# A change to a kernel

A Trainium2 kernel in Tile for eight cores. Each change is traced through the code before it is run; then its result is given, and at the end why.

## The inputs

From the reference program:

~~~python
kernel_name = 'mk_adj_resnorm_d4_adj_r2_2de0ff'
~~~

The reference program's inputs, by name, type and shape, before any split over the cores:

~~~text
x: bfloat16 [8, 1024, 128]
adj: bfloat16 [1024, 1024]
L0_gnn_W: bfloat16 [128, 128]
L0_gnn_b_lin: bfloat16 [128]
L0_gnn_b: bfloat16 [128]
L1_gnn_W1: bfloat16 [128, 256]
L1_gnn_W2: bfloat16 [256, 512]
L1_gnn_W3: bfloat16 [512, 128]
L2_gnn_W1: bfloat16 [256, 128]
L2_gnn_b1: bfloat16 [256]
L2_gnn_g1: bfloat16 [256]
L2_gnn_be1: bfloat16 [256]
L2_gnn_W2: bfloat16 [128, 256]
L2_gnn_b2: bfloat16 [128]
L2_gnn_g2: bfloat16 [128]
L2_gnn_be2: bfloat16 [128]
L3_gnn_W: bfloat16 [128, 384]
~~~

## The kernel

This version passes the check below. Parts that the changes do not touch are left out, as marked.

~~~python
import numpy as np
import concourse.bass as bass
import concourse.tile as tile
from concourse import mybir
BF = mybir.dt.bfloat16
F = mybir.dt.float32
U32 = mybir.dt.uint32
AF = mybir.ActivationFunctionType
ALU = mybir.AluOpType
AX = mybir.AxisListType
ET = mybir.EngineType
EPS = 1e-5
GROUPS = [list(range(8))]
SAFE = 24414.0 / 2
SHIFT = 25.0
LO, HI = 4.0e-36, 2.0e37
def input_shard_spec():
    return {"x": (("core_a", "core_b", "hbm"), None, None)}
def kernel(tc, ins, outs):
    with tc.manual_schedule(engines={ET.PE, ET.Activation, ET.DVE, ET.Pool, ET.SP}):
        body(tc, ins, outs)
def body(tc, ins, outs):
    nc = tc.nc
    out = outs[0]
    PE, ACT, DVE, POOL = nc.tensor, nc.scalar, nc.vector, nc.gpsimd
    PSUM = bass.MemoryType.PSUM
    pid = POOL.partition_id()
    def mm(o, l, r, start, stop, skip=False):
        return PE.matmul(o, l, r, start=start, stop=stop, skip_group_check=skip)
    def sl(c, w=512):
        return slice(c * w, c * w + w)
    with tc.tile_pool(name="cst", bufs=1) as cst:
        sbg = tc.tile_pool(name="sb0", bufs=1, side="right")
        sb = sbg.__enter__()
        ACT.preload_act_table_set("natural_log_exp_and_others")
        ident = cst.tile([128, 128], BF, name="ident")
        DVE.memset(ident[:], 1.0)
        POOL.affine_select(out=ident[:], in_=ident[:], compare_op=ALU.is_equal, fill=0.0, base=0,
                           pattern=[[-1, 128]], channel_multiplier=1)
        onesf = cst.tile([128, 1], F, name="onesf")
        DVE.memset(onesf[:], 1.0)
        minus = cst.tile([128, 1], F, name="minus")
        DVE.memset(minus[:], -1.0)
        lbias = cst.tile([128, 1], F, name="lbias")
        DVE.memset(lbias[:], -SHIFT)
        nident = cst.tile([128, 128], BF, name="nident")
        POOL.tensor_scalar(nident[:], ident[:], -2.0 ** 60, 0.0, ALU.mult, ALU.add)
        ones = cst.tile([128, 128], BF, name="ones")
        DVE.memset(ones[:], 1.0)
        epst = cst.tile([128, 1], F, name="epst")
        DVE.memset(epst[:], EPS)
        xn = cst.tile([128, 8, 128], BF, name="xn")
        xv = ins["x"][0].rearrange("(p t) c -> p t c", t=8)
        nc.sync.dma_start(out=xn[:, 0:4, :], in_=xv[:, 0:4, :])
        nc.scalar.dma_start(out=xn[:, 4:8, :], in_=xv[:, 4:8, :])
        W0 = cst.tile([128, 128], BF, name="W0")
        nc.scalar.dma_start(out=W0[:], in_=ins["L0_gnn_W"][:, :])
        def col(name, key, k, eng):
            t = cst.tile([128, k], BF, name=name)
            eng.dma_start(out=t[:], in_=ins[key].rearrange("(k p) -> p k", p=128))
            return t
        Aall = cst.tile([128, 8, 1024], BF, name="Aall")
        A = [Aall[:, t, :] for t in range(8)]
# ... lines 64 to 68 left out
        brow = cst.tile([128, 2, 128], BF, name="brow")
        nc.scalar.dma_start(out=brow[:, 0, :], in_=ins["L0_gnn_b_lin"].rearrange("(o c) -> o c", o=1).broadcast_to([128, 128]))
        nc.scalar.dma_start(out=brow[:, 1, :], in_=ins["L0_gnn_b"].rearrange("(o c) -> o c", o=1).broadcast_to([128, 128]))
        W1 = cst.tile([128, 256], BF, name="W1")
        nc.sync.dma_start(out=W1[:], in_=ins["L1_gnn_W1"][:, :])
        W2 = cst.tile([128, 2, 512], BF, name="W2")
        nc.sync.dma_start(out=W2[:], in_=ins["L1_gnn_W2"].rearrange("(k p) h -> p k h", p=128))
        W3 = cst.tile([128, 4, 128], BF, name="W3")
        nc.sync.dma_start(out=W3[:], in_=ins["L1_gnn_W3"].rearrange("(k p) h -> p k h", p=128))
        B1 = cst.tile([128, 2, 128], BF, name="B1")
        nc.sync.dma_start(out=B1[:], in_=ins["L2_gnn_W1"].rearrange("(k p) h -> p k h", p=128))
        B2 = cst.tile([128, 256], BF, name="B2")
        nc.sync.dma_start(out=B2[:], in_=ins["L2_gnn_W2"][:, :])
        WQ = cst.tile([128, 384], BF, name="WQ")
# ... lines 83 to 87 left out
        ATall = cst.tile([128, 8, 1024], BF, name="ATall")
        AT = [ATall[:, m, :] for m in range(8)]
        x1 = cst.tile([128, 8, 128], BF, name="x1")
        x2 = cst.tile([128, 8, 128], BF, name="x2")
        xs = cst.tile([128, 8, 128], BF, name="xs")
        x3 = cst.tile([128, 8, 128], BF, name="x3")
        qT = cst.tile([128, 1024], BF, name="qT")
        kT = cst.tile([128, 1024], BF, name="kT")
        va = cst.tile([128, 8, 4, 33], BF, name="va")
        DVE.memset(va[:, :, :, 32:33], 1.0)
        ha = cst.tile([128, 8, 129], BF, name="ha")
        DVE.memset(ha[:, :, 128:129], 1.0)
        def w8():
            return sb.tile([128, 1024], BF, name="w8", bufs=16)
        def gather(dst, src, name):
            with tc.collective(replica_groups=GROUPS, shared_outs=[dst], sems=1, stream=name) as cc:
                (recv,) = cc.sems
                cc.remote_dma_broadcast_einops(dst, src, remote_sem=recv, repeat="R p f -> S p R f")
                cc.wait_inc(recv, 16, acquire=[dst])
        class LN:
            def __init__(self, T):
                self.T = T
                self.st = sb.tile([128, T, 6], F, name="ln_st", bufs=3)
                self.mv = sb.tile([128, T, 2], F, name="ln_mv", bufs=6)
                self.rs = sb.tile([128, T], F, name="ln_rs", bufs=3)
                self.nm = None
            def stats(self, t, z):
                DVE.bn_stats(self.st[:, t, :], z)
            def aggr(self):
                for t in range(self.T):
                    DVE.bn_aggr(self.mv[:, t, :], self.st[:, t, :])
            def rstd(self, aggr=True):
                if aggr:
                    self.aggr()
                ACT.activation(self.rs[:], self.mv[:, :, 1], AF.Ln, bias=epst[:])
                ACT.activation(self.rs[:], self.rs[:], AF.Exp, scale=-0.5)
            def act_bias(self):
                self.nm = sb.tile([128, self.T], F, name="ln_nm", bufs=3)
                DVE.scalar_tensor_tensor(self.nm[:], self.mv[:, :, 0], -1.0, self.rs[:], ALU.mult, ALU.mult)
            def apply(self, t, z, res, eng):
                if eng is ACT:
                    ACT.activation(res, z, AF.Identity, bias=self.nm[:, t:t + 1], scale=self.rs[:, t:t + 1])
                else:
                    eng.tensor_scalar(res, z, self.mv[:, t, 0:1], self.rs[:, t:t + 1], ALU.subtract, ALU.mult)
        with tc.tile_pool(name="ps", bufs=1, space=PSUM) as ps:
            count = [0]
            def bk(i, shape=(512,), dt=F):
                count[0] += 1
                return ps.tile([128, *shape], dt, name=f"bk{count[0]}", offset=2048 * i)
            def pair(i):
                return [bk(i)[:], bk(i + 1)[:]]
            def warm(n, i):
                p = bk(i, (128,))
                for _ in range(n):
                    mm(p[:], ones[:], ones[:], True, True)
            warm(19, 7)
            xT = sb.tile([128, 8, 128], BF, name="xT")
            hT = sb.tile([128, 8, 128], BF, name="hT")
            hTn = hT[:].rearrange("d t p -> d p t")
            pb = [bk(c, (1024,), BF) for c in range(2)]
            for c in range(2):
                for j in range(4):
                    PE.transpose(pb[c][:, sl(j, 128)], xn[:, 4 * c + j, :], ident[:])
            xTf = xT[:].rearrange("c t p -> c (t p)")
            DVE.tensor_scalar(xTf[:, sl(0)].bitcast(U32), pb[0][:, sl(0)].bitcast(U32), 0, None, ALU.bitwise_or)
            ACT.copy(xTf[:, sl(1)], pb[1][:, sl(0)])
            hTf = hT[:].rearrange("c t p -> c (t p)")
            for c in range(2):
                p = bk(2 + c)
                mm(p[:], W0[:], xTf[:, sl(c)], True, True)
                if c == 0:
                    DVE.tensor_scalar(hTf[:, sl(c)], p[:], blin[:], None, ALU.add)
                else:
                    ACT.activation(hTf[:, sl(c)], p[:], AF.Identity, bias=blin[:])
            for c in range(2):
                p = bk(c)
                for j in range(4):
                    t = 4 * c + j
                    mm(p[:, sl(j, 128)], xT[:, t, :], W0[:], True, True)
                ACT.copy(ha[:, 4 * c:4 * c + 4, 0:128], p[:].rearrange("p (t c) -> p t c", c=128))
            bsum = sb.tile([128, 128], F, name="bsum")
            xb = sb.tile([128, 8, 128], F, name="xb")
            w0 = sb.tile([128, 8, 128], F, name="w0")
            z0 = sb.tile([128, 8, 128], F, name="z")
            Mk = sb.tile([128, 8, 1024], BF, name="Mk")
            hsq = sb.tile([128, 8, 128], F, name="hsq")
            dtmp = sb.tile([128, 8, 128], BF, name="dtmp")
            dA = sb.tile([128, 8], F, name="dA")
            fl = sb.tile([128, 8], F, name="fl")
            loff = sb.tile([128, 8], F, name="loff")
            lsum = sb.tile([128, 8], F, name="lsum")
            rin = sb.tile([128, 8], F, name="rin")
            s1 = sb.tile([128, 8], F, name="s1")
            s2 = sb.tile([128, 8], F, name="s2")
            for c in range(2):
                POOL.tensor_tensor(hsq[:, 4 * c:4 * c + 4, :], hT[:, 4 * c:4 * c + 4, :], hT[:, 4 * c:4 * c + 4, :], ALU.mult)
            def turn_adj(t, eng):
                p = bk(4 + t % 2, (8, 128), BF)
                for m in range(8):
                    PE.transpose(p[:, m, :], A[t][:, m::8], ident[:])
                d = ATall[:, :, sl(t, 128)]
                if eng is ACT:
                    ACT.copy(d, p[:])
                else:
                    DVE.tensor_scalar(d.bitcast(U32), p[:].bitcast(U32), 0, None, ALU.bitwise_or)
            def l0_limit(t, eng):
                eng.tensor_scalar(Mk[:, :, sl(t, 128)], ATall[:, :, sl(t, 128)], 2.0 ** 127, 0.0, ALU.mult, ALU.add)
            def l0_diag(ts):
                for t in ts:
                    POOL.tensor_tensor(dtmp[:, t, :], A[t][:, t::8], ident[:], ALU.mult)
            def l0_self(c):
                cs = slice(4 * c, 4 * c + 4)
                p = bk(7 if c == 0 else 4, (2, 4))
                for j in range(4):
                    mm(p[:, 0, j:j + 1], hsq[:, 4 * c + j, :], onesf[:], True, True)
                for j in range(4):
                    mm(p[:, 1, j:j + 1], dtmp[:, 4 * c + j, :], ones[:, 0:1], True, True)
                DVE.tensor_copy(dA[:, cs], p[:, 1, :])
                DVE.scalar_tensor_tensor(fl[:, cs], p[:, 0, :], -SHIFT, dA[:, cs], ALU.add, ALU.mult)
                ACT.activation(fl[:, cs], fl[:, cs], AF.Exp, scale=-1.0)
            units0 = [(0, 4, 2, m) for m in range(0, 8, 2)] + [(4, 2, 4, m) for m in (0, 4)] + [(6, 2, 4, m) for m in (0, 4)]
            E0, P0, O0 = {}, {}, {}
            def l0_first(n):
                t0, nt, mp, m0 = units0[n]
                w = 128 * nt
                S = bk(2 * (n % 2), (mp, w))
                for i in range(mp):
                    m = m0 + i
                    mine = t0 <= m < t0 + nt
                    bank = 512 // w
                    mm(S[:, i, :], hT[:, m, :], hTf[:, 128 * t0:128 * t0 + w], i % bank == 0, not mine, skip=True)
                    if mine:
                        mm(S[:, i, sl(m - t0, 128)], nident[:], ident[:], False, True, skip=True)
                E0[n] = w8()[:].rearrange("p (i w) -> p i w", i=mp)
                ACT.activation(E0[n], S[:], AF.Exp, bias=lbias[:])
            def l0_mask(n):
                t0, nt, mp, m0 = units0[n]
                w = 128 * nt
                P0[n] = w8()[:].rearrange("p (i w) -> p i w", i=mp)
                DVE.tensor_tensor(P0[n], E0[n], Mk[:, m0:m0 + mp, 128 * t0:128 * t0 + w], ALU.min)
            def l0_second(n):
                t0, nt, mp, m0 = units0[n]
                if m0 == 0:
                    O0[t0] = bk(6, (770,)) if t0 == 0 else bk(4 if t0 == 4 else 5, (258,))
                o = O0[t0]
                for i in range(mp):
                    for j in range(nt):
                        f = 512 * (j // 2) + 129 * (j % 2)
                        mm(o[:, f:f + 129], P0[n][:, i, sl(j, 128)], ha[:, m0 + i, :], m0 + i == 0 and j % 2 == 0, m0 + i == 7, skip=True)
            lns = [LN(4), LN(2), LN(2)]
            def l0_out(t0):
                l = lns[(0, 0, 1, 2)[t0 // 2]]
                nt = l.T
                cs = slice(t0, t0 + nt)
                o = O0[t0]
                for g in range(nt // 2):
                    DVE.tensor_copy(loff[:, t0 + 2 * g:t0 + 2 * g + 2], o[:, 512 * g + 128:512 * g + 258:129])
                DVE.tensor_tensor(lsum[:, cs], loff[:, cs], fl[:, cs], ALU.mult)
                DVE.tensor_tensor(lsum[:, cs], lsum[:, cs], dA[:, cs], ALU.add)
                DVE.reciprocal(rin[:, cs], lsum[:, cs])
                DVE.tensor_tensor(s2[:, cs], rin[:, cs], dA[:, cs], ALU.mult)
                DVE.tensor_tensor(s1[:, cs], rin[:, cs], fl[:, cs], ALU.mult)
                for j in range(nt):
                    DVE.scalar_tensor_tensor(w0[:, t0 + j, :], ha[:, t0 + j, 0:128], s2[:, t0 + j:t0 + j + 1], xb[:, t0 + j, :], ALU.mult, ALU.add)
                yield
                for j in range(nt):
                    f = 512 * (j // 2) + 129 * (j % 2)
                    DVE.scalar_tensor_tensor(z0[:, t0 + j, :], o[:, f:f + 128], s1[:, t0 + j:t0 + j + 1], w0[:, t0 + j, :], ALU.mult, ALU.add)
                    l.stats(j, z0[:, t0 + j, :])
                    if j == 1:
                        yield
                l.rstd()
                if t0 == 0:
                    for j in range(4):
                        l.apply(j, z0[:, j, :], x1[:, j, :], POOL)
                else:
                    l.act_bias()
                    l.apply(0, z0[:, t0, :], x1[:, t0, :], DVE)
                    l.apply(1, z0[:, t0 + 1, :], x1[:, t0 + 1, :], ACT)
            POOL.tensor_tensor(bsum[:], brow[:, 0, :], brow[:, 1, :], ALU.add)
            l0_diag(range(4))
            turn_adj(0, DVE)
            turn_adj(1, ACT)
            l0_limit(0, DVE)
            turn_adj(2, DVE)
            l0_limit(1, POOL)
            l0_first(0)
            turn_adj(3, DVE)
            l0_limit(2, DVE)
            l0_limit(3, DVE)
            for t in range(4):
                POOL.tensor_tensor(xb[:, t, :], xn[:, t, :], bsum[:], ALU.add)
            l0_diag(range(4, 8))
            l0_first(1)
            l0_self(0)
            l0_mask(0)
            def late(t):
                turn_adj(t, DVE)
                l0_limit(t, POOL)
            steps = {2: [lambda: late(4)], 3: [lambda: late(5)], 4: [lambda: late(6)],
                     5: [lambda: late(7), lambda: l0_self(1), lambda: [
                         POOL.tensor_tensor(xb[:, t, :], xn[:, t, :], bsum[:], ALU.add) for t in range(4, 8)]]}
            todo = []
            for i in range(2, 12):
                if i < 8:
                    l0_first(i)
                for step in steps.get(i, ()):
                    step()
                if i < 9:
                    l0_mask(i - 1)
                if i == 9:
                    p2 = pair(6)
                    for m in range(4):
                        for c in range(2):
                            mm(p2[c], x1[:, m, :], AT[m][:, sl(c)], m == 0, False)
                if 0 <= i - 2 < 8:
                    l0_second(i - 2)
                if todo:
                    if next(todo[0], "end") == "end":
                        todo.pop(0)
                if i - 2 in (3, 5, 7):
                    todo.append(l0_out({3: 0, 5: 4, 7: 6}[i - 2]))
            for g in todo:
                for _ in g:
                    pass
            junk = sb.tile([128, 1024], BF, name="junk")
            dsum = sb.tile([128, 8], F, name="dsum")
            both = [sb.tile([128, 1024], F, name="both", bufs=3) for t in range(8)]
            def degrees(ts, eng):
                for t in ts:
                    if eng is ACT:
                        ACT.activation(junk[:], both[t][:], AF.Identity, accum_out=dsum[:, t:t + 1])
                    else:
                        DVE.reduce_sum(dsum[:, t:t + 1], both[t][:], axis=AX.X)
            B1T = cst.tile([128, 256], BF, name="B1T")
            B2T = cst.tile([128, 2, 128], BF, name="B2T")
            def contract(p, lhs, rhs, m0=0):
                for m in range(m0, 6):
                    for c in range(2):
                        mm(p[c], lhs(m), rhs[m][:, sl(c)], m == 0, False)
                for c in range(2):
                    for m in (6, 7):
                        mm(p[c], lhs(m), rhs[m][:, sl(c)], False, m == 7)
            gT = w8()
            contract(p2, lambda m: x1[:, m, :], AT, 4)
            pw = bk(4, (1024,), BF)
            for k in range(2):
                PE.transpose(pw[:, sl(k, 128)], B1[:, k, :], ident[:])
                PE.transpose(pw[:, sl(2 + k, 128)], B2[:, sl(k, 128)], ident[:])
            bd = sb.tile([128, 2, 128], BF, name="bd")
            POOL.memset(bd[:], 0.0)
            for h in range(4):
                POOL.memset(bd[32 * h:32 * h + 32, :, sl(h, 32)], 1.0)
            pg = bk(5, (2, 128))
            for k in range(2):
                mm(pg[:, k, :], WQ[:, sl(k, 128)], WQ[:, sl(k, 128)], True, True)
            ACT.copy(gT[:, sl(0)], p2[0])
            DVE.tensor_copy(gT[:, sl(1)], p2[1])
            G = sb.tile([128, 2, 128], BF, name="G")
            DVE.tensor_tensor(G[:], pg[:], bd[:], ALU.mult)
            h1 = sb.tile([128, 8, 256], BF, name="h1")
            for k in range(4):
# ... lines 350 to 354 left out
                if k % 2 == 0:
                    ACT.activation(o, pk[:], AF.Relu)
                else:
                    DVE.tensor_scalar(o, pk[:], 0.0, None, ALU.max)
            ACT.copy(B1T[:], pw[:, 0:256])
            ACT.copy(B2T[:], pw[:, 256:512].rearrange("p (k c) -> p k c", c=128))
            g2T = [w8() for k in range(2)]
            pg = bk(5, (2, 128))
            for k in range(2):
                mm(pg[:, k, :], G[:, k, :], G[:, 1 - k, :], True, True)
            GG = sb.tile([128, 2, 128], BF, name="GG")
            ACT.copy(GG[:], pg[:])
            X = sb.tile([128, 128], F, name="X")
            tr = sb.tile([128, 1], F, name="tr")
            trb = sb.tile([128, 3], BF, name="trb")
            pts = sb.tile([128, 3], F, name="pts")
            ok = sb.tile([128, 8], F, name="ok")
            chk = sb.tile([128, 1024], BF, name="chk")
            cnt = sb.tile([128, 1], F, name="cnt")
            cnts = sb.tile([128, 8], F, name="cnts")
            cnt1 = sb.tile([128, 1], F, name="cnt1")
            redoi = sb.tile([128, 1], mybir.dt.int32, name="redoi")
            mine = Aall[:, bass.ds(pid, 1), :].rearrange("p o m -> p (o m)")
            POOL.tensor_scalar(chk[:], mine, 0.0, 1.0, ALU.is_equal, ALU.mult)
            POOL.tensor_tensor(chk[:], chk[:], mine, ALU.add)
            ACT.activation(chk[:], chk[:], AF.Square, bias=minus[:], accum_out=cnt[:])
            gather(cnts[:].rearrange("p (r o) -> p r o", o=1), cnt[:], "chk")
            for t in range(8):
                POOL.tensor_tensor(both[t][:], A[t], AT[t], ALU.add)
            def flags():
                DVE.reduce_sum(cnt1[:], cnts[:], axis=AX.X)
                DVE.tensor_scalar(ok[:], loff[:], HI, None, ALU.is_le)
                DVE.scalar_tensor_tensor(ok[:], lsum[:], LO, ok[:], ALU.is_ge, ALU.mult)
                for l, t in zip(lns, (0, 4, 6)):
                    o = ok[:, t:t + l.T]
                    DVE.scalar_tensor_tensor(o, l.mv[:, :, 1], 1.0e30, o, ALU.is_le, ALU.mult)
                DVE.reduce_sum(bad[:], ok[:], axis=AX.X)
                DVE.tensor_scalar(bad[:], bad[:], -1.0, 8.0, ALU.mult, ALU.add)
                DVE.tensor_tensor(trb[:, 1:2], bad[:], cnt1[:], ALU.add)
                DVE.tensor_copy(trb[:, 2:3], cnt1[:])
            good = sb.tile([128, 1], F, name="good")
            bad = sb.tile([128, 1], F, name="bad")
            badi = sb.tile([128, 1], mybir.dt.int32, name="badi")
            WQs = cst.tile([128, 128], BF, name="WQs")
            for k in range(2):
                pg = pair(6 - 2 * k)
                contract(pg, lambda m: h1[:, m, sl(k, 128)], AT)
                if k == 0:
                    px = bk(0, (2, 128))
                    for i in range(2):
                        mm(px[:, i, :], GG[:, 1 - i, :], GG[:, i, :], True, True)
                    ACT.copy(X[:], px[:, 0, :])
                if k == 1:
                    flags()
                if k == 0:
                    DVE.tensor_tensor(X[:], X[:], px[:, 1, :], ALU.mult)
                    DVE.reduce_sum(tr[:], X[:], axis=AX.X)
                    DVE.tensor_copy(trb[:, 0:1], tr[:])
                else:
                    pt = bk(3, (3,))
                    mm(pt[:], ones[:], trb[:], True, True)
                ACT.copy(g2T[k][:, sl(0)], pg[0])
                DVE.tensor_copy(g2T[k][:, sl(1)], pg[1])
            h2T = [w8() for k in range(4)]
            pq = {}
            def w2(q, k):
                for c in range(2):
                    mm(pq[q][c], W2[:, k, sl(q, 128)], g2T[k][:, sl(c)], k == 0, k == 1)
            def relu2(q):
                ACT.activation(h2T[q][:, sl(0)], pq[q][0], AF.Relu)
                DVE.tensor_scalar(h2T[q][:, sl(1)], pq[q][1], 0.0, None, ALU.max)
            pq[0] = pair(0)
            w2(0, 0)
            DVE.tensor_copy(pts[:], pt[:])
            pq[1] = pair(2)
            w2(1, 0)
            w2(0, 1)
            relu2(0)
            degrees((0, 1), ACT)
            w2(1, 1)
            relu2(1)
            degrees((2, 3), DVE)
            DVE.tensor_scalar(good[:], pts[:, 2:3], 0.0, None, ALU.is_equal)
            DVE.scalar_tensor_tensor(good[:], pts[:, 0:1], SAFE, good[:], ALU.is_lt, ALU.mult)
            DVE.tensor_scalar(redoi[:], pts[:, 1:2], 0.0, None, ALU.not_equal)
            DVE.tensor_scalar(bad[:], good[:], -1.0, 1.0, ALU.mult, ALU.add)
            DVE.tensor_copy(badi[:], bad[:])
            DVE.tensor_scalar(WQs[:], WQ[:, 0:128], good[:], None, ALU.mult)
            DVE.tensor_scalar(bad[:], bad[:], 2.0 ** 100, None, ALU.mult)
            DVE.tensor_scalar(va[:, :, :, 32:33], va[:, :, :, 32:33], bad[:], None, ALU.add)
            pq[2] = pair(4)
            w2(2, 0)
            w2(2, 1)
            relu2(2)
            degrees((4,), DVE)
            degrees((5,), ACT)
            pq[3] = pair(6)
            w2(3, 0)
            w2(3, 1)
            relu2(3)
            degrees((6,), DVE)
            degrees((7,), ACT)
            s3 = sb.tile([128, 8, 128], BF, name="s3")
            for c in range(2):
                p = bk(c)
                for q in range(4):
                    for j in range(4):
                        mm(p[:, sl(j, 128)], h2T[q][:, sl(4 * c + j, 128)], W3[:, q, :], q == 0 and j == 0, q == 3, skip=True)
                (ACT.copy if c == 0 else DVE.tensor_copy)(s3[:, 4 * c:4 * c + 4, :].rearrange("p t c -> p (t c)"), p[:])
            deg = sb.tile([128, 8], F, name="deg")
            DVE.scalar_tensor_tensor(deg[:], dsum[:], 1.0, dA[:], ALU.add, ALU.subtract)
            dinv = cst.tile([128, 8], F, name="dinv")
            ACT.activation(dinv[:], deg[:], AF.Ln)
            ACT.activation(dinv[:], dinv[:], AF.Exp, scale=-0.5)
            dhi = sb.tile([128, 8], BF, name="dhi")
            dlo = sb.tile([128, 8], F, name="dlo")
            DVE.tensor_copy(dhi[:], dinv[:])
            DVE.tensor_tensor(dlo[:], dinv[:], dhi[:], ALU.subtract)
            dd = sb.tile([128, 2, 1024], BF, name="dd")
            for t in range(8):
                POOL.tensor_scalar(dd[:, 0, sl(t, 128)], ident[:], dinv[:, t:t + 1], 0.0, ALU.mult, ALU.add)
                POOL.tensor_scalar(dd[:, 1, sl(t, 128)], ident[:], dlo[:, t:t + 1], 0.0, ALU.mult, ALU.add)
            pz = [bk(2 + i, (256,)) for i in range(4)]
            za = [pz[t // 2][:, sl(t % 2, 128)] for t in range(8)]
            for t in range(8):
                mm(za[t], ident[:], x1[:, t, :], t % 2 == 0, False, skip=True)
            for ts, ms in ((range(4), range(4)), (range(4), range(4, 8)), (range(4, 8), range(8))):
                for t in ts:
                    for m in ms:
                        mm(za[t], AT[m][:, sl(t, 128)], s3[:, m, :], False, m == 7, skip=True)
            rd = sb.tile([128, 8], F, name="rd")
            nmd = sb.tile([128, 8], F, name="nmd")
            ls = [LN(4), LN(4)]
            def l1_norm():
                for c in range(2):
# ... lines 490 to 493 left out
                    l.rstd()
                    DVE.tensor_tensor(rd[:, cs], l.rs[:], dinv[:, cs], ALU.mult)
                    DVE.scalar_tensor_tensor(nmd[:, cs], l.mv[:, :, 0], -1.0, rd[:, cs], ALU.mult, ALU.mult)
                    for j in range(2):
                        t = 4 * c + j
                        DVE.tensor_scalar(xs[:, t, :], za[t], l.mv[:, j, 0:1], rd[:, t:t + 1], ALU.subtract, ALU.mult)
                        t += 2
                        ACT.activation(xs[:, t, :], za[t], AF.Identity, bias=nmd[:, t:t + 1], scale=rd[:, t:t + 1])
            redo_flag = nc.values_load(redoi[0:1, 0:1], min_val=0, max_val=1)
            l1_norm()
            def redo():
                sq = Mk
                DVE.tensor_tensor(sq[:], ATall[:], ATall[:], ALU.mult)
                qt = sb.tile([128, 128], BF, name="redo_q")
                sm = sb.tile([128, 16], F, name="redo_s")
                zt = sb.tile([128, 128], F, name="redo_z")
                ex, ext = [sb.tile([128, 1024], BF, name=f"redo{i}") for i in range(2)]
                big = sb.tile([128, 1024], F, name="T", bufs=2)
                with tc.For_i(0, 8, 1) as t:
                    ACT.copy(qt[:], hT[:, bass.ds(t, 1), :].rearrange("d o p -> d (o p)"))
                    S = bk(0, (1024,))
                    for c in range(2):
                        mm(S[:, sl(c)].rearrange("d (p t) -> d p t", t=8), qt[:], hTn[:, sl(c, 64), :], True, True)
                    DVE.tensor_tensor(big[:], S[:], Aall[:, bass.ds(t, 1), :].rearrange("p o m -> p (o m)"), ALU.mult)
                    DVE.tensor_scalar(junk[:], big[:], 0.0, None, ALU.is_equal)
                    DVE.scalar_tensor_tensor(big[:], junk[:], -1.0e16, big[:], ALU.mult, ALU.add)
                    DVE.reduce_max(sm[:, 0:1], big[:], axis=AX.X)
                    DVE.tensor_scalar(sm[:, 1:2], sm[:, 0:1], -1.0, None, ALU.mult)
                    ACT.activation(ex[:], big[:], AF.Exp, bias=sm[:, 1:2])
                    p = bk(6, (1024,), BF)
                    for m in range(8):
                        PE.transpose(p[:, sl(m, 128)], ex[:, m::8], ident[:])
                    ACT.copy(ext[:], p[:])
                    o = bk(7, (129,))
                    for m in range(8):
                        mm(o[:], ext[:, sl(m, 128)], ha[:, m, :], m == 0, m == 7)
                    DVE.reciprocal(sm[:, 2:3], o[:, 128:129])
                    DVE.scalar_tensor_tensor(zt[:], o[:, 0:128], sm[:, 2:3], xb[:, bass.ds(t, 1), :].rearrange("p o c -> p (o c)"), ALU.mult, ALU.add)
                    DVE.bn_stats(sm[:, 4:10], zt[:])
                    DVE.bn_aggr(sm[:, 10:12], sm[:, 4:10])
                    ACT.activation(sm[:, 12:13], sm[:, 11:12], AF.Ln, bias=epst[:])
                    ACT.activation(sm[:, 12:13], sm[:, 12:13], AF.Exp, scale=-0.5)
                    DVE.tensor_scalar(x1[:, bass.ds(t, 1), :].rearrange("p o c -> p (o c)"), zt[:], sm[:, 10:11], sm[:, 12:13], ALU.subtract, ALU.mult)
                S2 = [sq[:, m, :] for m in range(8)]
                p = pair(6)
                contract(p, lambda m: x1[:, m, :], S2)
                for c in range(2):
                    DVE.tensor_copy(gT[:, sl(c)], p[c])
                for k in range(4):
                    p = bk(k % 2)
                    for j in range(2):
                        mm(p[:, sl(j, 256)], gT[:, sl(2 * k + j, 128)], W1[:], True, True)
                    DVE.tensor_scalar(h1[:, 2 * k:2 * k + 2, :].rearrange("p t c -> p (t c)"), p[:], 0.0, None, ALU.max)
                for k in range(2):
                    p = pair(6 * k)
                    contract(p, lambda m: h1[:, m, sl(k, 128)], S2)
                    for c in range(2):
                        DVE.tensor_copy(g2T[k][:, sl(c)], p[c])
                for q in range(4):
                    p = pair(6 * (q % 2))
                    for c in range(2):
                        for k in range(2):
                            mm(p[c], W2[:, k, sl(q, 128)], g2T[k][:, sl(c)], k == 0, k == 1)
                        DVE.tensor_scalar(h2T[q][:, sl(c)], p[c], 0.0, None, ALU.max)
                for c in range(2):
                    p = bk(c)
                    for q in range(4):
                        for j in range(4):
                            mm(p[:, sl(j, 128)], h2T[q][:, sl(4 * c + j, 128)], W3[:, q, :], q == 0 and j == 0, q == 3, skip=True)
                    DVE.tensor_copy(s3[:, 4 * c:4 * c + 4, :].rearrange("p t c -> p (t c)"), p[:])
                for t in range(8):
                    mm(za[t], ident[:], x1[:, t, :], t % 2 == 0, False, skip=True)
                for t in range(8):
                    for m in range(8):
                        mm(za[t], S2[m][:, sl(t, 128)], s3[:, m, :], False, m == 7, skip=True)
                l1_norm()
            with tc.If(redo_flag == 1):
                redo()
            def x2_apply(c, engines):
                ls[c].act_bias()
                for j, e in enumerate(engines):
                    ls[c].apply(j, za[4 * c + j], x2[:, 4 * c + j, :], e)
            x2_apply(0, (DVE, DVE, ACT, ACT))
            agc = w8()
            af = sb.tile([128, 1024], F, name="T", bufs=2)
            ref = sb.tile([128, 1], F, name="ref")
            nref = sb.tile([128, 1], F, name="nref")
            rhl = sb.tile([128, 2], BF, name="rhl")
            dB = sb.tile([128, 1024], F, name="T", bufs=2)
            p2 = pair(0)
            for m in range(4):
                for c in range(2):
                    mm(p2[c], xs[:, m, :], AT[m][:, sl(c)], m == 0, False, skip=True)
            for h in range(2):
                p = bk(6 + h)
                for s in range(2):
                    mm(p[:], ones[:], dd[:, s, sl(h)], s == 0, s == 1)
                ACT.copy(dB[:, sl(h)], p[:])
            for c in range(2):
                for m in range(4, 8):
                    mm(p2[c], xs[:, m, :], AT[m][:, sl(c)], False, False, skip=True)
                for j in range(4):
                    mm(p2[c][:, sl(j, 128)], xs[:, 4 * c + j, :], ident[:], False, j == 3, skip=True)
# ... lines 597 to 615 left out
            wr = sb.tile([128, 2], F, name="wr")
            def batch_stats(tiles, K, tag, shift=None):
                st = sb.tile([128, K, 3], F, name=f"bst{tag}")
                DVE.memset(st[:, :, 0:1], 1.0)
                raw = sb.tile([128, K, 2, 6], F, name=f"braw{tag}")
# ... lines 621 to 629 left out
                al = sb.tile([128, 8, K * 3], F, name=f"ball{tag}")
                gather(al[:], st[:].rearrange("p k s -> p (k s)"), "bn" + tag)
                mv = sb.tile([128, K, 2], F, name=f"bmv{tag}")
                for k in range(K):
                    DVE.bn_aggr(mv[:, k, :], al[:, :, 3 * k:3 * k + 3])
                rs = sb.tile([128, K], F, name=f"brs{tag}")
# ... lines 636 to 639 left out
            sc = sb.tile([128, 2], F, name="sc")
            tb = sb.tile([128, 2], F, name="tb")
# ... lines 642 to 659 left out
            sc2 = sb.tile([128, 1], F, name="sc2")
            tb2 = sb.tile([128, 1], F, name="tb2")
            flag = nc.values_load(badi[0:1, 0:1], min_val=0, max_val=1)
            nm2 = sb.tile([128, 1], F, name="nm2")
# ... lines 664 to 676 left out
            for j in range(4):
                ls[1].stats(j, za[4 + j])
            def x3_apply(c, j, eng):
                ls[c].apply(j, za[4 * c + j], x3[:, 4 * c + j, :], eng)
            ls[0].act_bias()
# ... lines 682 to 686 left out
            def turn_x3(c, i):
                p = bk(i, (1024,), BF)
                for j in range(4):
                    PE.transpose(p[:, sl(j, 128)], x3[:, 4 * c + j, :], ident[:])
                DVE.tensor_scalar(x3T[:, sl(c)].bitcast(U32), p[:, sl(0)].bitcast(U32), 0, None, ALU.bitwise_or)
            def proj(c, i, w, dst, copy):
                p = bk(i)
                mm(p[:], w[:], x3T[:, sl(c)], True, True)
                copy(dst[:, sl(c)], p[:])
            def proj_v(c, i):
                p = bk(i)
                for j in range(4):
                    t = 4 * c + j
                    mm(p[:, sl(j, 128)], x3T[:, sl(t, 128)], WQ[:, 256:384], True, True)
                DVE.tensor_copy(va[:, 4 * c:4 * c + 4, :, 0:32], p[:].rearrange("p (t h d) -> p t h d", t=4, h=4))
# ... lines 702 to 709 left out
            SCALE = float(1.0 / np.sqrt(32.0))
            ov = out.rearrange("b (p t) c -> p b t c", t=8)
            fin = cst.tile([128, 8, 128], BF, name="fin")
# ... lines 713 to 716 left out
            def first(n):
                t0, nt, mp, hp2, m0 = units[n]
                w = 128 * nt
                cols = slice(128 * t0, 128 * t0 + w)
                S = bk(2 * (n % 3), (2, mp, w))
                for i in range(mp):
                    for h in range(2):
                        r = 32 * (2 * hp2 + h)
                        mm(S[:, h, i, :], kT[r:r + 32, sl(m0 + i, 128)], qT[r:r + 32, cols], True, True)
                E = w8()[:].rearrange("p (h i w) -> p h i w", h=2, i=mp)
                ACT.activation(E, S[:], AF.Exp, scale=SCALE)
                Et[n] = E
            def mask(n):
                t0, nt, mp, hp2, m0 = units[n]
                w = 128 * nt
                cols = slice(128 * t0, 128 * t0 + w)
                E = Et[n]
                P = Pt[n] = w8()[:].rearrange("p (h i w) -> p h i w", h=2, i=mp)
                mk = ATall[:, m0:m0 + mp, cols]
                DVE.tensor_tensor(P, E, mk[:, None].broadcast_to([128, 2, mp, w]), ALU.mult)
            def second(n):
                t0, nt, mp, hp2, m0 = units[n]
                P = Pt[n]
                if m0 == 0:
                    acs[t0, hp2] = bk(6 + hp2, (4, 2, 33))
                    if hp2 == 0:
                        z3s[t0] = sb.tile([128, nt, 128], F, name=f"z3_{t0}")
# ... lines 744 to 750 left out
            def finish(t0, nt, hp2):
# ... lines 752 to 754 left out
                ri = sb.tile([128, 4, 2], F, name="ri", bufs=2)
# ... lines 756 to 774 left out
                ev = cst.tile([128, 8, 128 * nt], BF, name=f"ev{t0}")
# ... lines 776 to 778 left out
            x3r = sb.tile([128, 8, 128], F, name="z")
            POOL.tensor_copy(x3r[:], x3[:])
            def careful():
                def wide(i):
                    return sb.tile([128, 1024], BF, name=("P", "PT")[i % 2], bufs=2)
                xc, qc, kc, vc = wide(0), wide(1), wide(0), wide(1)
                pc, tcm = [sb.tile([128, 1024], BF, name=f"careful{i}") for i in range(2)]
                miss = junk
                qt = sb.tile([128, 128], BF, name="careful_q")
                small = sb.tile([128, 4], F, name="careful_s")
                big = sb.tile([128, 1024], F, name="T", bufs=2)
# ... lines 790 to 804 left out
                with tc.For_i(0, 8, 1) as t:
                    DVE.tensor_scalar(miss[:], Aall[:, bass.ds(t, 1), :].rearrange("p o m -> p (o m)"), 0.0, None, ALU.is_equal)
                    ACT.copy(qt[:], qc[:, bass.ds(t * 128, 128)])
                    for h in range(4):
                        r = slice(32 * h, 32 * h + 32)
                        S = bk(4, (1024,))
# ... lines 811 to 860 left out
~~~

## The check

Each version is built for the chip and then run in the instruction-level simulator with its race detector on. The run must end, and the outputs must be finite and agree with the reference within bounds. A version can fail by a data race, a semaphore race, a deadlock, NaN or inf, wrong values, a read of memory that it has not written, or a refusal by the build. The simulator fills memory that was never written with NaN and refuses most reads of bytes that still belong to an earlier tile. Tile gives a tile its slot at its first write; tiles of one tag take their slots in the order in which the code first writes them, while other ready work may be reordered; a deadlock over slots is found when the kernel is built. The race detector takes semaphore waits and drains, with what follows from them, as order. Queue order serves between TensorE's matmuls and transposes, except in the row-tile case below; on another engine it does not order a compute instruction's write after an earlier compute instruction's read, whatever the distance. It also counts as data races, when nothing orders them, two engines on one PSUM bank and 32-partition quadrant, reads included; two matmuls from different row tiles of one tiling mode into one bank and quadrant; and two Pool instructions in which different Q7 cores both read or both write the same 16 partitions, the cores being counted from each operand's start partition. A wait on an engine's compute instruction covers its earlier compute instructions. Most reads of SBUF or PSUM bytes last written under another tensor's name are refused, padding included.

## Change 1, to the kernel above

~~~diff
--- before.py
+++ after.py
@@ -152,19 +152,20 @@
             DVE.tensor_scalar(xTf[:, sl(0)].bitcast(U32), pb[0][:, sl(0)].bitcast(U32), 0, None, ALU.bitwise_or)
             ACT.copy(xTf[:, sl(1)], pb[1][:, sl(0)])
             hTf = hT[:].rearrange("c t p -> c (t p)")
-            for c in range(2):
+            def hx(c):
                 p = bk(2 + c)
                 mm(p[:], W0[:], xTf[:, sl(c)], True, True)
                 if c == 0:
                     DVE.tensor_scalar(hTf[:, sl(c)], p[:], blin[:], None, ALU.add)
                 else:
                     ACT.activation(hTf[:, sl(c)], p[:], AF.Identity, bias=blin[:])
-            for c in range(2):
-                p = bk(c)
-                for j in range(4):
-                    t = 4 * c + j
-                    mm(p[:, sl(j, 128)], xT[:, t, :], W0[:], True, True)
-                ACT.copy(ha[:, 4 * c:4 * c + 4, 0:128], p[:].rearrange("p (t c) -> p t c", c=128))
+            def hnat():
+                for c in range(2):
+                    p = bk(6 + c)
+                    for j in range(4):
+                        t = 4 * c + j
+                        mm(p[:, sl(j, 128)], xT[:, t, :], W0[:], True, True)
+                    ACT.copy(ha[:, 4 * c:4 * c + 4, 0:128], p[:].rearrange("p (t c) -> p t c", c=128))
             bsum = sb.tile([128, 128], F, name="bsum")
             xb = sb.tile([128, 8, 128], F, name="xb")
             w0 = sb.tile([128, 8, 128], F, name="w0")
@@ -179,12 +180,17 @@
             rin = sb.tile([128, 8], F, name="rin")
             s1 = sb.tile([128, 8], F, name="s1")
             s2 = sb.tile([128, 8], F, name="s2")
-            for c in range(2):
+            def l0_square(c):
                 POOL.tensor_tensor(hsq[:, 4 * c:4 * c + 4, :], hT[:, 4 * c:4 * c + 4, :], hT[:, 4 * c:4 * c + 4, :], ALU.mult)
+            turned = {}
             def turn_adj(t, eng):
-                p = bk(4 + t % 2, (8, 128), BF)
+                p = turned[t] = bk(4 + t % 2, (8, 128), BF)
                 for m in range(8):
                     PE.transpose(p[:, m, :], A[t][:, m::8], ident[:])
+                if eng is not None:
+                    evac(t, eng)
+            def evac(t, eng):
+                p = turned[t]
                 d = ATall[:, :, sl(t, 128)]
                 if eng is ACT:
                     ACT.copy(d, p[:])
@@ -202,6 +208,7 @@
                     mm(p[:, 0, j:j + 1], hsq[:, 4 * c + j, :], onesf[:], True, True)
                 for j in range(4):
                     mm(p[:, 1, j:j + 1], dtmp[:, 4 * c + j, :], ones[:, 0:1], True, True)
+                yield
                 DVE.tensor_copy(dA[:, cs], p[:, 1, :])
                 DVE.scalar_tensor_tensor(fl[:, cs], p[:, 0, :], -SHIFT, dA[:, cs], ALU.add, ALU.mult)
                 ACT.activation(fl[:, cs], fl[:, cs], AF.Exp, scale=-1.0)
@@ -247,6 +254,7 @@
                 DVE.reciprocal(rin[:, cs], lsum[:, cs])
                 DVE.tensor_tensor(s2[:, cs], rin[:, cs], dA[:, cs], ALU.mult)
                 DVE.tensor_tensor(s1[:, cs], rin[:, cs], fl[:, cs], ALU.mult)
+                yield
                 for j in range(nt):
                     DVE.scalar_tensor_tensor(w0[:, t0 + j, :], ha[:, t0 + j, 0:128], s2[:, t0 + j:t0 + j + 1], xb[:, t0 + j, :], ALU.mult, ALU.add)
                 yield
@@ -258,67 +266,77 @@
                         yield
                 l.rstd()
                 if t0 == 0:
+                    l.act_bias()
                     for j in range(4):
-                        l.apply(j, z0[:, j, :], x1[:, j, :], POOL)
+                        l.apply(j, z0[:, j, :], x1[:, j, :], (POOL, ACT)[j % 2])
                 else:
                     l.act_bias()
                     l.apply(0, z0[:, t0, :], x1[:, t0, :], DVE)
                     l.apply(1, z0[:, t0 + 1, :], x1[:, t0 + 1, :], ACT)
+            def xbias(ts):
+                for t in ts:
+                    POOL.tensor_tensor(xb[:, t, :], xn[:, t, :], bsum[:], ALU.add)
             POOL.tensor_tensor(bsum[:], brow[:, 0, :], brow[:, 1, :], ALU.add)
-            l0_diag(range(4))
-            turn_adj(0, DVE)
-            turn_adj(1, ACT)
-            l0_limit(0, DVE)
+            selfs = [l0_self(0), l0_self(1)]
+            turn_adj(0, None)
+            l0_diag((0,))
+            hx(0)
+            turn_adj(1, None)
+            hx(1)
+            evac(0, DVE)
+            xbias(range(2))
+            l0_diag((1, 2))
+            l0_first(0)
+            l0_square(0)
+            evac(1, ACT)
+            l0_limit(0, POOL)
             turn_adj(2, DVE)
-            l0_limit(1, POOL)
-            l0_first(0)
+            l0_first(1)
             turn_adj(3, DVE)
             l0_limit(2, DVE)
             l0_limit(3, DVE)
-            for t in range(4):
-                POOL.tensor_tensor(xb[:, t, :], xn[:, t, :], bsum[:], ALU.add)
-            l0_diag(range(4, 8))
-            l0_first(1)
-            l0_self(0)
+            l0_limit(1, POOL)
+            hnat()
+            l0_diag((3,))
+            next(selfs[0])
             l0_mask(0)
-            def late(t):
-                turn_adj(t, DVE)
-                l0_limit(t, POOL)
-            steps = {2: [lambda: late(4)], 3: [lambda: late(5)], 4: [lambda: late(6)],
-                     5: [lambda: late(7), lambda: l0_self(1), lambda: [
-                         POOL.tensor_tensor(xb[:, t, :], xn[:, t, :], bsum[:], ALU.add) for t in range(4, 8)]]}
+            l0_square(1)
+            steps = {2: [lambda: turn_adj(4, ACT), lambda: l0_limit(4, POOL), lambda: next(selfs[0], 0)],
+                     3: [lambda: turn_adj(5, DVE), lambda: l0_limit(5, POOL)],
+                     4: [lambda: turn_adj(6, ACT), lambda: l0_limit(6, POOL), lambda: xbias((2, 3))],
+                     5: [lambda: turn_adj(7, DVE), lambda: l0_limit(7, POOL),
+                         lambda: l0_diag(range(4, 8)), lambda: next(selfs[1]), lambda: xbias(range(4, 8))],
+                     6: [lambda: next(selfs[1], 0)]}
             todo = []
-            for i in range(2, 12):
+            for i in range(2, 11):
                 if i < 8:
                     l0_first(i)
                 for step in steps.get(i, ()):
                     step()
                 if i < 9:
                     l0_mask(i - 1)
-                if i == 9:
-                    p2 = pair(6)
-                    for m in range(4):
-                        for c in range(2):
-                            mm(p2[c], x1[:, m, :], AT[m][:, sl(c)], m == 0, False)
-                if 0 <= i - 2 < 8:
+                if i < 10:
                     l0_second(i - 2)
-                if todo:
+                for _ in range({6: 1, 7: 2, 8: 2, 9: 3}.get(i, 0)):
                     if next(todo[0], "end") == "end":
                         todo.pop(0)
                 if i - 2 in (3, 5, 7):
                     todo.append(l0_out({3: 0, 5: 4, 7: 6}[i - 2]))
+            p2 = pair(6)
+            for m in range(4):
+                for c in range(2):
+                    mm(p2[c], x1[:, m, :], AT[m][:, sl(c)], m == 0, False)
+            pdeg = bk(3, (8,))
+            for t in range(8):
+                for m in range(8):
+                    mm(pdeg[:, t:t + 1], AT[m][:, sl(t, 128)], ones[:, 0:1], t == 0 and m == 0, False, skip=True)
+                    mm(pdeg[:, t:t + 1], A[m][:, t::8], ones[:, 0:1], False, m == 7, skip=True)
+            deg = sb.tile([128, 8], F, name="deg")
             for g in todo:
                 for _ in g:
                     pass
+            DVE.tensor_tensor(deg[:], pdeg[:], dA[:], ALU.subtract)
             junk = sb.tile([128, 1024], BF, name="junk")
-            dsum = sb.tile([128, 8], F, name="dsum")
-            both = [sb.tile([128, 1024], F, name="both", bufs=3) for t in range(8)]
-            def degrees(ts, eng):
-                for t in ts:
-                    if eng is ACT:
-                        ACT.activation(junk[:], both[t][:], AF.Identity, accum_out=dsum[:, t:t + 1])
-                    else:
-                        DVE.reduce_sum(dsum[:, t:t + 1], both[t][:], axis=AX.X)
             B1T = cst.tile([128, 256], BF, name="B1T")
             B2T = cst.tile([128, 2, 128], BF, name="B2T")
             def contract(p, lhs, rhs, m0=0):
@@ -379,8 +397,6 @@
             POOL.tensor_tensor(chk[:], chk[:], mine, ALU.add)
             ACT.activation(chk[:], chk[:], AF.Square, bias=minus[:], accum_out=cnt[:])
             gather(cnts[:].rearrange("p (r o) -> p r o", o=1), cnt[:], "chk")
-            for t in range(8):
-                POOL.tensor_tensor(both[t][:], A[t], AT[t], ALU.add)
             def flags():
                 DVE.reduce_sum(cnt1[:], cnts[:], axis=AX.X)
                 DVE.tensor_scalar(ok[:], loff[:], HI, None, ALU.is_le)
@@ -430,10 +446,8 @@
             w2(1, 0)
             w2(0, 1)
             relu2(0)
-            degrees((0, 1), ACT)
             w2(1, 1)
             relu2(1)
-            degrees((2, 3), DVE)
             DVE.tensor_scalar(good[:], pts[:, 2:3], 0.0, None, ALU.is_equal)
             DVE.scalar_tensor_tensor(good[:], pts[:, 0:1], SAFE, good[:], ALU.is_lt, ALU.mult)
             DVE.tensor_scalar(redoi[:], pts[:, 1:2], 0.0, None, ALU.not_equal)
@@ -446,14 +460,10 @@
             w2(2, 0)
             w2(2, 1)
             relu2(2)
-            degrees((4,), DVE)
-            degrees((5,), ACT)
             pq[3] = pair(6)
             w2(3, 0)
             w2(3, 1)
             relu2(3)
-            degrees((6,), DVE)
-            degrees((7,), ACT)
             s3 = sb.tile([128, 8, 128], BF, name="s3")
             for c in range(2):
                 p = bk(c)
@@ -461,10 +471,8 @@
                     for j in range(4):
                         mm(p[:, sl(j, 128)], h2T[q][:, sl(4 * c + j, 128)], W3[:, q, :], q == 0 and j == 0, q == 3, skip=True)
                 (ACT.copy if c == 0 else DVE.tensor_copy)(s3[:, 4 * c:4 * c + 4, :].rearrange("p t c -> p (t c)"), p[:])
-            deg = sb.tile([128, 8], F, name="deg")
-            DVE.scalar_tensor_tensor(deg[:], dsum[:], 1.0, dA[:], ALU.add, ALU.subtract)
             dinv = cst.tile([128, 8], F, name="dinv")
-            ACT.activation(dinv[:], deg[:], AF.Ln)
+            ACT.activation(dinv[:], deg[:], AF.Ln, bias=onesf[:])
             ACT.activation(dinv[:], dinv[:], AF.Exp, scale=-0.5)
             dhi = sb.tile([128, 8], BF, name="dhi")
             dlo = sb.tile([128, 8], F, name="dlo")
~~~

### Trace

**Step 1. Hunks in order.**
- `hx(c)` wraps the h matmul (banks 2 and 3). `hnat()` wraps natural-order h, moved from banks 0/1 to 6/7.
- `l0_square(c)` wraps the Pool squares. `turn_adj` may postpone its copy, and `evac` does it from `turned[t]` (banks 4/5).
- `l0_self` becomes a generator: matmuls, `yield`, then DVE and ACT reads (bank 7 or 4).
- `l0_out` gains one yield. For `t0 == 0` it calls `act_bias` (tag `ln_nm`) and alternates POOL and ACT.
- The schedule is rewritten, `p2` moves after the loop, and `pdeg` (bank 3) and `deg` are new.
- `both`, `dsum`, `degrees` and the old `deg` go. `Ln` takes `bias=onesf[:]`.

**Step 2. Early banks.** `pb` holds banks 0 and 1 and is copied out before `hx`. The PE sequence is turn 0 (bank 4), `hx(0)` (2), turn 1 (5), `hx(1)` (3), `l0_first(0)`, turn 2 (4), `l0_first(1)`, turn 3 (5), `hnat` (6, 7). Unit 0 has shape (2, 512) fp32, 4096 bytes, so it takes banks 0–1; unit 1 takes 2–3.

Does any new tile come before the last reader of the old one in its bank? `evac(0, DVE)` precedes turn 2, `evac(1, ACT)` precedes turn 3, and both `hx` copies precede `l0_first(1)`. `warm` used bank 7 with PE only. Each reuse therefore waits only on work written earlier, so these queues contain no cycle.

**Step 3. Inputs of the first units.** `l0_first(0)` reads `hT[:, 0:2]` and `hTf[:, 0:512]`, all from `hx(0)`. `l0_first(2)` reads tiles 4 and 5, from `hx(1)`. `l0_mask(0)` reads `Mk[:, 0:2, 0:512]`, which needs limits 0 to 3. The code issues 0 on Pool, 2 and 3 on DVE, then 1 on Pool, all before `l0_mask(0)`, each after its `evac`. Nothing is read unwritten here.

**Step 4. The `l0_self` generators.** Creating them runs nothing. `next(selfs[0])` takes bank 7 after `hnat`'s ACT copy. Its inputs are `hsq` 0–3 from `l0_square(0)` and `dtmp` 0–3 from the diag calls `(0,)`, `(1, 2)` and `(3,)`, all earlier. Its second half runs in the steps of i=2.

Could `O0[0]`, 770 fp32 or 3080 bytes across banks 6 and 7, be asked for before that? `l0_second(0)` comes after the steps in the same trip, so no.

`next(selfs[1])` at i=5 takes bank 4 after turn 6's ACT copy at i=4. It needs `l0_square(1)`, issued before the loop, and `l0_diag(range(4, 8))`, the step just before. It finishes at i=6, whose `l0_second(4)` then opens `O0[4]` in bank 4, after the steps. The order holds.

**Step 5. Loop trips.** i runs from 2 to 10: firsts 2–7, masks 1–7 at i=2–8, seconds 0–7 at i=2–9. `l0_mask(4)` at i=5 needs columns 512–767, from limits 4 and 5 at i=2 and 3. `l0_mask(6)` at i=7 needs limits 6 and 7, at i=4 and 5. `O0[6]` opens bank 5 at i=8, after turn 7's copy at i=5. `w8` hands out E and P tiles for eight units, 16 in all, in the old order, and `gT` still follows as the 17th.

**Step 6. The `next(todo[0])` counts.** Can the list be empty at a `next`? `l0_out` now has four pieces: sums, `w0`, the first two z, the rest. `l0_out(0)` is appended at the end of i=5. i=6 takes one piece and i=7 two; i=8 takes the fourth, pops it, and takes the first piece of `l0_out(4)`, appended at the end of i=7. i=9 takes three pieces and pops it; the range ends exactly there. `l0_out(6)` is appended afterwards and drained by `for g in todo`. There is no IndexError.

Data: `O0[0]` ends with second 3 at i=5 and is read from i=6. `xb` 2–3 are written at i=4 and used at i=7. `fl[4:8]` is ready at i=6 and used at i=8. `O0[4]` ends at i=7, `O0[6]` at i=9.

**Step 7. `act_bias` for unit group 0.** `nm` is [128, 4] fp32, written by DVE after `rstd`; ACT reads columns 1 and 3, Pool reads `mv` and `rs` in SBUF. `ln_nm` has three slots and now gets three tiles in layer 0. A fourth waits for the first one's ACT reads, which are issued long before. Pool touches no PSUM.

**Step 8. `p2` and `pdeg`.** `pair(6)` follows `l0_out(0)`'s last read of banks 6/7, at i=8. `x1` 0–3 are written in that same piece, and `contract(p2, ..., 4)` continues with tiles 4–7.

`pdeg` takes bank 3 after unit 7's Exp. Its first matmul has `t == 0 and m == 0`. The Trainium skill's PSUM page says such a flag clears the bits of the whole bank over the written quadrants, and that a later matmul without it overwrites where the bit is clear. With M=128 all four quadrants are cleared, so columns 1–7 start by overwriting and then add. All eight columns fit one bank.

**Step 9. Is the degree the same sum?** `AT[m][q, 128t+p]` is A at row 8p+t, column 8q+m. Contracting over q and summing over m gives the row sum of node 8p+t. `A[m][:, t::8]` contracted over q gives the column sum of that same node. The old code summed `A[t]` (row) and `AT[t]` (column), so the total agrees in fp32. `- dA` is in the DVE op and `+ 1` is now `bias=onesf[:]`, an fp32 [128, 1] of 1.0 set at the start. Lhs and rhs are both bf16 in SBUF. DVE takes one PSUM input, `pdeg`, beside `dA` in SBUF.

**Step 10. Who reads bank 3 next?** `DVE.tensor_tensor(deg[:], pdeg[:], ...)` is issued before `pw`, `pg` and the h1 tiles. Lines 350 to 354 are left out, but any bank 3 tile there comes later.

**Step 11. Removed names.** No printed line still uses `both`, `dsum` or `degrees`. `junk` is different: its earlier writer was `degrees(..., ACT)`, outside any block. Now its first printed write is `DVE.tensor_scalar(junk[:], big[:], ...)` inside redo's If and loop, and `careful` reuses it as `miss`, in a place partly left out.

Is it read unwritten? In redo the read follows the write, and in `careful` the printed line writes `miss` at the start of each trip. The values close. Whether Tile minds a tile first written in one block and used in another is not stated by the printed lines; `redo` tiles such as `big` also get first writes inside the loop. It remains a small build risk.

**Step 12. Pool and space.** New Pool operands all start at partition 0, so cores and partitions match. SBUF shrinks by three 4096-byte `both` slots per partition.

**Step 13. Weighing.** No bank is reused before its reader, every generator count comes out exact, and the degree algebra agrees. The riskiest new access is the `pdeg` accumulation in bank 3, closed by `t == 0 and m == 0, False, skip=True` with the DVE read before any later bank 3 tile. `junk`'s moved first write is the residual doubt. The forecast is that the version passes.

Verdict before the run: it passes the check (chance of passing: 77 in 100).

### Result

The version passed the check.

## Why change 1 passed

A near version deadlocked:

~~~text
concourse.bass_interp.DeadlockException: Deadlock detected!
Tile bk17_344 (needed by I-345, InstMatmult from kernel.py::29) is waiting for a slot of tag 'offset=12288 bytes=4096 bufs=1 align_bytes=32' of pool 'ps' (bufs=1); live tiles on the bytes of that tag's free slots: bk14_314.
If tiles on the same bytes must be live at the same time, give one of them other bytes, for example with offset= or a larger ring window.
Core 0, ins I-346, InstMatmult from kernel.py::29 deadlocked waiting for instruction I-345, InstMatmult from kernel.py::29 to start in instruction I-346
[cut]
~~~

From that version to this one:

~~~diff
--- before.py
+++ after.py
@@ -302,10 +302,10 @@
             l0_mask(0)
             l0_square(1)
-            steps = {2: [lambda: turn_adj(4, ACT), lambda: l0_limit(4, POOL)],
-                     3: [lambda: turn_adj(5, DVE), lambda: l0_limit(5, POOL), lambda: next(selfs[0], 0)],
+            steps = {2: [lambda: turn_adj(4, ACT), lambda: l0_limit(4, POOL), lambda: next(selfs[0], 0)],
+                     3: [lambda: turn_adj(5, DVE), lambda: l0_limit(5, POOL)],
                      4: [lambda: turn_adj(6, ACT), lambda: l0_limit(6, POOL), lambda: xbias((2, 3))],
                      5: [lambda: turn_adj(7, DVE), lambda: l0_limit(7, POOL),
                          lambda: l0_diag(range(4, 8)), lambda: next(selfs[1]), lambda: xbias(range(4, 8))],
-                     7: [lambda: next(selfs[1], 0)]}
+                     6: [lambda: next(selfs[1], 0)]}
             todo = []
             for i in range(2, 11):
@@ -316,16 +316,15 @@
                 if i < 9:
                     l0_mask(i - 1)
-                if i == 9:
-                    p2 = pair(6)
-                    for m in range(4):
-                        for c in range(2):
-                            mm(p2[c], x1[:, m, :], AT[m][:, sl(c)], m == 0, False)
                 if i < 10:
                     l0_second(i - 2)
-                if todo:
+                for _ in range({6: 1, 7: 2, 8: 2, 9: 3}.get(i, 0)):
                     if next(todo[0], "end") == "end":
                         todo.pop(0)
                 if i - 2 in (3, 5, 7):
                     todo.append(l0_out({3: 0, 5: 4, 7: 6}[i - 2]))
+            p2 = pair(6)
+            for m in range(4):
+                for c in range(2):
+                    mm(p2[c], x1[:, m, :], AT[m][:, sl(c)], m == 0, False)
             pdeg = bk(3, (8,))
             for t in range(8):
~~~

The easiest place to break is the split `l0_self`. Its first half opens bank 7 for c = 0; the DVE reads that free it come after the new `yield`. `l0_second(0)`, in trip i=2, opens `bk(6, (770,))`: 3080 bytes, padded to 4096, so banks 6 and 7. This version puts `next(selfs[0], 0)` in the steps of i=2, and the loop runs the steps before `l0_second(i - 2)`. Bank 7's readers are thus issued before its next owner.

The near version put that call in the steps of i=3. Its message fits: offset 12288 is 6 × 2048. Counting the `bk` calls in code order, `bk14` is the tile of `l0_self(0)` and `bk17` is `O0[0]`.

The cycle there is likely this: PE stops at I-345 for the slot. The freeing DVE reads, `DVE.tensor_copy(dA[:, cs], p[:, 1, :])` and the `DVE.scalar_tensor_tensor` after it, stand behind `turn_adj(5, DVE)`, whose copy needs PE transposes queued after I-345. The message shows I-346 behind I-345. That new tiles wait for the old tile's accessors comes from the message and the stated slot rule.

The same hunk moves the second half of `l0_self(1)` from i=7 to i=6, ahead of `bk(4, ...)` in `l0_second(4)`; whether the later place alone would block was not run.

On a chip. No chip run of this version is shown, and a pass in the simulator leaves that open.

The trace in hindsight. Step 4 decided it: it asked whether `O0[0]` could be requested before the reads of bank 7 and closed that with the steps standing before `l0_second(0)` in the same trip. The near version's message confirms that this was the real risk. Step 6's recount of the `next` calls also holds: 1, 2, 2 and 3 pieces, with both generators popped by i=9.

No step that the forecast rests on proved false. Step 1 is loose where it puts ACT among the reads of bank 7 or 4: after the `yield` only the two DVE operations read that tile, and ACT reads `fl` in SBUF. Step 13 named `pdeg` as the riskiest access; its closing line is sound, but the recorded failure lay at the place of step 4.

The pass settles the doubt of step 11 about `junk` for the build and this simulated run, and the degree sum of step 9 for the test's inputs. Step 9's row layout of `A` rested on left-out lines, and step 10 partly on others.

To carry over. When a helper that opens a PSUM tile is split into an opening half and a reading half, check for each bank that the reading half is issued before the next tile on any of those bytes, counting tiles that span two banks, and that no copy queued ahead of it needs PE work behind that tile.
